# A change to a kernel

A Trainium2 kernel in raw Bass. Each change is traced through the code before it is run; then its result is given, and at the end why.

## The inputs

From the reference program:

~~~python
kernel_name = 'mk_xattn_ffn_d1_seqx_r4_f7fc60'
~~~

The reference program's inputs, by name, type and shape:

~~~text
x: float32 [4, 1024, 256]
ctx_768: float32 [4, 154, 192]
L0_xattn_Wq: float32 [256, 1024]
L0_xattn_Wk: float32 [192, 1024]
L0_xattn_Wv: float32 [192, 1024]
L0_xattn_Wo: float32 [1024, 256]
L0_xattn_bo: float32 [256]
L0_ffn_w_gate: float32 [704, 256]
L0_ffn_w_up: float32 [704, 256]
L0_ffn_w_down: float32 [256, 704]
~~~

## The kernel

This version passes the check below. Parts that the changes do not touch are left out, as marked.

~~~python
from contextlib import ExitStack
import concourse.bass as bass
from concourse import mybir
ALU = mybir.AluOpType
ACT = mybir.ActivationFunctionType
AX_X = mybir.AxisListType.X
F32 = mybir.dt.float32
F32R = mybir.dt.float32r
U32 = mybir.dt.uint32
P = 128
BLOCK = 16
EPS = 1e-5
# ... lines 13 to 15 left out
LEAST_SCALE = 1e-12
def xattn_ffn_kernel(nc: bass.Bass, x, ctx_768, Wq, Wk, Wv, Wo, bo, w_gate, w_up, w_down, out):
    NB, N, C = x.shape
    _, M, CC = ctx_768.shape
    INNER = Wq.shape[1]
    F = w_gate.shape[0]
    D = 64
    H = INNER // D
    SCALE = float(D) ** -0.5
    KT = C // P
    PAIRS = H // 2
    GROUPS = H // 4
    TILES = NB * N // P
# ... lines 29 to 32 left out
    MP = P + REM
    UM = 2 * M
    FT = -(-F // P)
    FP = FT * P
    Q = 4
    QF = F // Q
    QB = QF // BLOCK
# ... lines 40 to 43 left out
    out_rows = out.rearrange("b n c -> (b n) c")
    ctx_rows = ctx_768.rearrange("b m c -> (b m) c")
    with ExitStack() as stack:
        def sb(name, shape, dt=F32):
            return stack.enter_context(nc.sbuf_tensor(name, shape, dt))
        def sem(name):
            return stack.enter_context(nc.semaphore(name))
        ident = sb("ident", [P, P])
# ... lines 52 to 55 left out
        Wq_sb = [sb(f"Wq_{n}", [P, KT, INNER], F32R) for n in ("hi", "lo")]
        ctxT = sb("ctxT", [P, 3, NB * M])
        WGU = sb("WGU", [P, KT, 2, 2, F], F32R)
        WD = sb("WD", [P, FT, 2 * C], F32R)
        K_sb = [sb(f"K_{n}", [P, PAIRS, UM], F32R) for n in ("hi", "lo")]
        VT = sb("VT", [P, PAIRS, 2 * MP])
        B_sb = sb("B_sb", [P, GROUPS * 5, 2 * C], F32R)
        xT = [sb(f"xT_{n}", [P, KT, 2 * P], F32R) for n in ("hi", "lo")]
        q_sb = [sb(f"q_{n}", [P, PAIRS, 2 * P], F32R) for n in ("hi", "lo")]
        xa = [sb(f"xa{i}", [P, C]) for i in range(2)]
        xr = [sb(f"xr{i}", [P, C]) for i in range(2)]
        probs = sb("probs", [P, H, MP])
        pT = [[sb(f"pT_{n}{i}", [P, 3, P], F32R) for n in ("hi", "lo")] for i in range(2)]
# ... lines 69 to 74 left out
        st2, mv2, rs2, nm2 = ln[1]
        pow_arg, minus = small[:, 20:21], small[:, 21:22]
        x1_both = sb("x1_both", [P, 2, C])
        x1 = [x1_both[:, i, :] for i in range(2)]
        y_xn = sb("y_xn", [P, 3 * C])
        y, xn = [y_xn[:, i * C:(i + 1) * C] for i in range(2)], y_xn[:, 2 * C:3 * C]
        scales = sb("scales", [P, 2 * (C + F) // BLOCK])
        cuts = [0, C // BLOCK, 2 * C // BLOCK, (2 * C + F) // BLOCK, 2 * (C + F) // BLOCK]
        xsc, xri, hsc, hri = (scales[:, a:b] for a, b in zip(cuts, cuts[1:]))
        xqT = [sb(f"xqT_{n}", [P, KT, P], F32R) for n in ("hi", "lo")]
        eh = sb("eh", [P, FP])
        gu = sb("gu", [P, 2, QF])
        hn, hc = sb("hn", [P, FP]), sb("hc", [P, F])
        xc = hc[:, 0:C]
        hqT = [sb(f"hqT_{n}", [P, FT, P], F32R) for n in ("hi", "lo")]
        probs_rows = probs[:, :, :].rearrange("p h m -> p (h m)")
        Wq_raw = probs_rows[:, 0:KT * INNER].rearrange("p (k n) -> p k n", k=KT)
        VT_rows = VT[:, :, :].rearrange("p u n -> p (u n)")
        ctx_raw = VT_rows[:, 0:CTX_T * 2 * P].rearrange("p (r c) -> p r c", r=CTX_T)
# ... lines 94 to 104 stand in the diff
            return (ps_s[0], ps_s[1], ps_t, ps_o, ps_o)[r][:, (r == 4) * 2 * P:(r == 4) * 2 * P + 2 * P]
        ld_ctx, ld_w, ld_wkv, ld_wo, ld_bo = (sem(n) for n in ("ld_ctx", "ld_w", "ld_wkv", "ld_wo", "ld_bo"))
        ld_wq = [sem("ld_wq0"), sem("ld_wq1")]
        ld_raw = [sem(f"ld_raw{i}") for i in range(5)]
        ld_xa = [sem("ld_xa0"), sem("ld_xa1")]
        ld_xr = [sem("ld_xr0"), sem("ld_xr1")]
        st_y = [sem("st_y0"), sem("st_y1")]
        pad_p, cpad_v, ident_p, pow_p, kpad_p = (sem(n) for n in ("pad_p", "cpad_v", "ident_p", "pow_p", "kpad_p"))
        pre_mm, pre_ev, wq_hi, wq_lo, ppad_v = (sem(n) for n in ("pre_mm", "pre_ev", "wq_hi", "wq_lo", "ppad_v"))
        raw_v, raw_p, raw_mm, raw_hi, raw_lo = (sem(n) for n in ("raw_v", "raw_p", "raw_mm", "raw_hi", "raw_lo"))
        k_mm, k_hi, k_lo, v_mm, v_ev = (sem(n) for n in ("k_mm", "k_hi", "k_lo", "v_mm", "v_ev"))
        b_mm, b_hi, b_lo = sem("b_mm"), sem("b_hi"), sem("b_lo")
        ln1_v, ln1_p, xln1_a = sem("ln1_v"), sem("ln1_p"), sem("xln1_a")
        xT_mm, xT_hi, xT_lo = sem("xT_mm"), sem("xT_hi"), sem("xT_lo")
        q_mm, q_hi, q_lo = sem("q_mm"), sem("q_hi"), sem("q_lo")
        s_mm, max_v, exp_a, rsum_v, norm_p = (sem(n) for n in ("s_mm", "max_v", "exp_a", "rsum_v", "norm_p"))
        t_mm, pT_hi, pT_lo, o_mm = sem("t_mm"), sem("pT_hi"), sem("pT_lo"), sem("o_mm")
        xr_p, x1_v, ln2_v, ln2_p, xln2_a = (sem(n) for n in ("xr_p", "x1_v", "ln2_v", "ln2_p", "xln2_a"))
        xq_v, xq_p, xqT_mm, xqT_hi, xqT_lo = (sem(n) for n in ("xq_v", "xq_p", "xqT_mm", "xqT_hi", "xqT_lo"))
# ... lines 124 to 133 stand in the diff
            step(1, 1, out_=False)
            step(2, 0)
            step(2, 1)
            with eng.Fori(1, NB) as b:
                step(b * PPB - 1, 0, setup=("v", b))
                step(b * PPB - 1, 1, setup=("k", b))
                step(b * PPB, 0, setup=("roll", b))
                step(b * PPB, 1, setup=("settle", b))
                with eng.Fori(1, PPB - 1) as j:
                    step(b * PPB + j, 0)
                    step(b * PPB + j, 1)
# ... lines 145 to 154 stand in the diff
        def q_unit(t, par, k):
            return q_slots(t, par).get(k)
        JOBS = {
            "start": {0: [("K", 2, "0"), ("K", 3, "1")], 1: [("V", 0, "0"), ("V", 1, "1")],
                      2: [("A", 0, "0"), ("C", 0, "1")], 3: [("D", 0, "0"), ("V", 2, "1")],
                      4: [("V", 3, "0"), ("A", 1, "1")], 5: [("C", 1, "0"), ("A", 2, "1")],
                      6: [("C", 2, "0"), ("D", 1, "q"), ("A", 3, "1")], 7: [("C", 3, "0")]},
            "v": {0: [("V", 0, "0")], 1: [("V", 1, "1")], 3: [("V", 2, "q")], 5: [("V", 3, "q")]},
            "k": {2: [("K", 0, "q")], 4: [("K", 1, "q")], 7: [("K", 2, "0"), ("A", 0, "1")]},
# ... lines 164 to 210 left out
        def parts(ps, n):
            return ps[:, 0:n * P].rearrange("p (k n) -> p k n", n=P)
# ... lines 213 to 234 left out
        def _(sp):
# ... lines 236 to 239 left out
            def load_raw(c):
                into = raw[RAW_IN[c]]
# ... lines 242 to 291 left out
            def store(pair, par):
                t = 2 * pair + par
                sp.wait_ge(y_v, t + 1)
                sp.dma_start(out_rows[bass.ts(t, P), :], y[par]).then_inc(st_y[par], 16)
# ... lines 296 to 312 left out
            with sp.Fori(1, NB - 1) as b:
# ... lines 314 to 322 left out
                sp.wait_ge(k_mm, KV * (b + 1))
# ... lines 324 to 333 left out
            sp.wait_ge(v_mm, KV * (b + 1))
# ... lines 335 to 339 left out
            end = TILES // 2
            residual(end - 2, 0)
            store(end - 4, 0)
            residual(end - 2, 1)
            sp.wait_ge(xT_mm, end)
            load_xa(0, bass.ts(0, P))
            store(end - 4, 1)
            residual(end - 1, 0)
            store(end - 3, 0)
            residual(end - 1, 1)
# ... lines 350 to 357 stand in the diff
        def _(pool):
            pool.memset(ident[:, :], 0.0).then_inc(ident_p, 1)
            pool.wait_ge(ident_p, 1)
            pool.affine_select(out=ident[:, :], in_=ident[:, :], compare_op=ALU.not_equal, fill=1.0,
                               base=0, pattern=[[-1, P]], channel_multiplier=1).then_inc(ident_p, 1)
            for v, value in ((pow_arg, -0.5), (minus, -1.0)):
                pool.memset(v, value).then_inc(pow_p, 1)
            pool.memset(hn[:, F:FP], 0.0).then_inc(pad_p, 1)
            pool.memset(K_sb[0][:, :, :].bitcast(F32), 0.0).then_inc(kpad_p, 1)
            def fp4(v, c, scale, done, before, ready, stages=range(3)):
                b = v.rearrange("p (b k) -> p b k", k=BLOCK)
                for i in stages:
                    if i == 0:
                        pool.wait_ge(*ready)
                        pool.tensor_tensor(v, v, c, ALU.add).then_inc(done, 1)
                    else:
                        pool.wait_ge(done, before + i)
                    if i == 1:
                        pool.tensor_tensor(v, v, c, ALU.subtract).then_inc(done, 1)
                    if i == 2:
                        pool.tensor_tensor(b, b, scale.unsqueeze(2).to_broadcast(list(b.shape)), ALU.mult)\
                            .then_inc(done, 1)
            def rstd(mv, rs, nm, ready, done, before):
                pool.wait_ge(*ready)
                pool.tensor_tensor(rs, rs, mv[:, 1:2], ALU.add).then_inc(done, 1)
                pool.tensor_tensor(nm, mv[:, 0:1], minus, ALU.mult).then_inc(done, 1)
                pool.wait_ge(done, before + 2)
                pool.tensor_tensor(rs, rs, pow_arg, ALU.pow).then_inc(done, 1)
                pool.wait_ge(done, before + 3)
                pool.tensor_tensor(nm, nm, rs, ALU.mult).then_inc(done, 1)
# ... lines 388 to 398 left out
            def normalise(t, u):
                pool.wait_ge(rsum_v, PAIRS * t + u + 1)
                unit = probs[:, 2 * u:2 * u + 2, 0:M]
                pool.tensor_tensor(unit, unit, rsum[:, 2 * u:2 * u + 2].unsqueeze(2)
                                   .to_broadcast([P, 2, M]), ALU.mult).then_inc(norm_p, 1)
            def quantise_hidden(n, stages):
                fp4(hn[:, 0:F], hc[:, :], hsc[:, :], hq_p, 3 * n, (hq_v, 9 * n + 9), stages)
            def step(pair, par, own=True, before=True, gate=True, down=True, out_=True, ahead=True, queries=True,
                     setup=None):
                t = 2 * pair + par
                e, f, d = t - 1, t - 2, t - 3
                for k in range(SLOTS):
                    if before and k == 0:
                        normalise(e, PAIRS - 1)
                    if own and k >= 1:
                        normalise(t, k - 1)
                    if raw_at(t, k, 2) is not None:
                        round_chunk(raw_at(t, k, 2))
                    if own and k == 0:
                        pool.wait_ge(ld_xr[par], 16 * (pair + 1))
                        if isinstance(t, int) and t == 0:
                            pool.wait_ge(ld_bo, 16)
                        pool.tensor_tensor(xr[par][:, :], xr[par][:, :], bo_all[:, :], ALU.add).then_inc(xr_p, 1)
                    if down and 1 <= k < 4:
                        quantise_hidden(d, (k - 1,))
                    if isinstance(t, int) and t == 0 and k == 1:
                        rstd(mv1, rs1, nm1, (ln1_v, 9), ln1_p, 8)
                    if isinstance(t, int) and t == 1 and k == 0:
                        pool.wait_ge(b_mm, B_JOBS)
                        for c in range(DOWN, CHUNKS):
                            pool.memset(raw[RAW_IN[c]][:, F:FP], 0.0).then_inc(pad_p, 1)
                    if isinstance(t, int) and t == 4 and k == 5:
                        pool.wait_ge(raw_mm, RAW_T[CHUNKS])
                        pool.memset(VT[:, :, :], 0.0).then_inc(pad_p, 1)
                    if own and ahead and k == 3:
                        rstd(mv1, rs1, nm1, (ln1_v, 3 * t + 12), ln1_p, 4 * t + 12)
                    if before and k == 4:
                        rstd(mv2, rs2, nm2, (ln2_v, 3 * e + 3), ln2_p, 4 * e)
                    if before and k == 6:
                        pool.wait_ge(xq_v, 6 * e + 4)
                        xb = xn.rearrange("p (b k) -> p b k", k=BLOCK)
                        pool.tensor_tensor(xb, xb, xri[:, :].unsqueeze(2).to_broadcast(list(xb.shape)), ALU.mult)\
# ... lines 441 to 447 stand in the diff
                act.wait_ge(*ready)
                act.activation(dst, src, ACT.Copy).then_inc(done, 1)
            def q_hi_part(pair, u):
                hi_part(q_sb[0][:, u, :], ps_q[:, 0:2 * P], (q_mm, PAIRS * pair + u + 1), q_hi)
            def take_hi(job, b):
                kind, i, bank_ = job
                if kind == "V":
                    act.wait_ge(v_mm, KV * b + i + 1)
                    if i == 0:
                        act.wait_ge(pad_p, 2 if isinstance(b, int) else 5)
                    for s in range(2):
                        h = slice(D * s, D * s + D)
                        ins = act.activation(VT[h, 2 * i:2 * i + 2, s * MP:s * MP + M],
                                             pair_of(BANKS[bank_], M)[h], ACT.Copy)
                    ins.then_inc(v_ev, 1)
                if kind == "K":
# ... lines 464 to 466 left out
                    for s in range(2):
                        h = slice(D * s, D * s + D)
                        ins = act.activation(k_dst(0, i, s), pair_of(BANKS[bank_], M)[h], ACT.Copy)
                    ins.then_inc(k_hi, 1)
# ... lines 471 to 476 left out
            def context(r):
# ... lines 478 to 480 left out
                for half in range(2):
                    h = slice(D * half, D * half + D)
                    ins = act.activation(ctxT[h, 1 + half, cols], ctx_bank(r)[h, P:P + rows], ACT.Copy)
# ... lines 484 to 508 left out
            def weights_hi(t, u):
                if some(PAIRS * t + u - 1):
                    act.wait_ge(o_mm, PAIRS * t + u - 1)
                hi_part(pT[u % 2][0][:, 0:blocks(u), :], parts(ps_t, blocks(u)), (t_mm, PAIRS * t + u + 1), pT_hi)
            def step(pair, par, own=True, before=True, gate=True, down=True, out_=True, ahead=True, queries=True,
# ... lines 514 to 516 left out
                for k in range(SLOTS):
# ... lines 518 to 532 left out
                    if gate and 3 <= k < Q + 3:
                        q = k - 3
                        quarter = slice(q * QF, (q + 1) * QF)
                        if q == 0 and not some(f):
                            act.wait_ge(raw_mm, RAW_T[DOWN])
                        elif q == 0:
                            act.wait_ge(hq_v, 9 * f - 2)
                        act.wait_ge(gu_mm, Q * f + q + 1)
                        act.activation(eh[:, quarter], ps_g[q % 2][:, 0:QF], ACT.Tanh, scale=0.5).then_inc(th_a, 1)
                    if own:
                        act.wait_ge(max_v, PAIRS * t + k + 1)
                        for s in range(2):
                            h = 2 * k + s
                            ins = act.activation(probs[:, h, 0:M], ps_s[k % 2][:, s * M:(s + 1) * M], ACT.Exp,
                                                 bias=negmax[:, h:h + 1], accum_out=sums[:, h:h + 1])
                        ins.then_inc(exp_a, 1)
# ... lines 549 to 552 left out
                    if before and k == 5:
                        act.wait_ge(ln2_p, 4 * e + 4)
                        if some(e):
                            act.wait_ge(xqT_mm, e)
                        act.activation(xn, x1[1 - par], ACT.Identity, bias=nm2[:, :], scale=rs2[:, :])\
                           .then_inc(xln2_a, 1)
                    if turn_at(t, k, 0) is not None:
                        chunk_hi(turn_at(t, k, 0))
                    if down and k == 2:
                        at = pair - 2 + par
                        act.wait_ge(x1_v, d + 1)
# ... lines 564 to 570 stand in the diff
                dve.wait_ge(*ready)
                dve.tensor_tensor(dst, src, hi.bitcast(F32), ALU.subtract).then_inc(done, 1)
            def q_lo_part(pair, u):
                lo_part(q_sb[1][:, u, :], ps_q[:, 0:2 * P], q_sb[0][:, u, :], (q_hi, PAIRS * pair + u + 1), q_lo)
            def take_lo(job, b):
                kind, i, bank_ = job
                if kind == "K":
                    dve.wait_ge(k_hi, KV * b + i + 1)
                    for s in range(2):
                        h = slice(D * s, D * s + D)
                        ins = dve.tensor_tensor(k_dst(1, i, s), pair_of(BANKS[bank_], M)[h],
                                                k_dst(0, i, s).bitcast(F32), ALU.subtract)
                    ins.then_inc(k_lo, 1)
# ... lines 584 to 586 left out
            def stats(src, st, mv, rs, ready, v, before):
                dve.wait_ge(*ready)
                dve.bn_stats(st, src).then_inc(v, 1)
                dve.wait_ge(v, before + 1)
                dve.memset(rs, EPS).then_inc(v, 1)
                dve.bn_aggr(mv, st).then_inc(v, 1)
            def largest(src, am, v):
                dve.tensor_reduce(am, src.rearrange("p (b k) -> p b k", k=BLOCK), AX_X, ALU.max,
                                  apply_absolute_value=True).then_inc(v, 1)
            def fp4_scales(am, sc, ri, v, before):
                dve.wait_ge(v, before + 1)
                dve.tensor_scalar(sc, am, 1.0 / 6.0, LEAST_SCALE, ALU.mult, ALU.max).then_inc(v, 1)
                dve.wait_ge(v, before + 2)
                dve.reciprocal(ri, sc).then_inc(v, 1)
            def scaled(dst, src, ri, v, before):
                b = src.rearrange("p (b k) -> p b k", k=BLOCK)
                dve.wait_ge(v, before + 3)
                dve.scalar_tensor_tensor(dst.rearrange("p (b k) -> p b k", k=BLOCK), b, TIES_DOWN,
                                         ri.unsqueeze(2).to_broadcast(list(b.shape)), ALU.mult, ALU.mult)\
                    .then_inc(v, 1)
            def power(n_, c, ready, v):
                dve.wait_ge(*ready)
                dve.tensor_scalar(c.bitcast(U32), n_.bitcast(U32), EXPONENT, None, ALU.bitwise_and).then_inc(v, 1)
            def rounder(c, v, before):
                dve.wait_ge(v, before + 5)
                dve.tensor_scalar(c, c, STEP, STEP, ALU.mult, ALU.max).then_inc(v, 1)
# ... lines 613 to 656 left out
            def weights_lo(t, u):
                n = blocks(u)
                lo_part(pT[u % 2][1][:, 0:n, :], parts(ps_t, n), pT[u % 2][0][:, 0:n, :],
                        (pT_hi, PAIRS * t + u + 1), pT_lo)
            def invert_sums(t, u):
                dve.wait_ge(exp_a, PAIRS * t + u + 1)
                dve.reciprocal(rsum[:, 2 * u:2 * u + 2], sums[:, 2 * u:2 * u + 2]).then_inc(rsum_v, 1)
# ... lines 664 to 673 left out
            def step(pair, par, own=True, before=True, gate=True, down=True, out_=True, ahead=True, queries=True,
# ... lines 675 to 677 left out
                for k in range(SLOTS):
# ... lines 679 to 734 left out
                    if before and k == 5:
                        dve.wait_ge(xln2_a, e + 1)
                        if some(e):
                            dve.wait_ge(xq_p, 4 * e)
                        largest(xn, xri[:, :], xq_v)
                        fp4_scales(xri[:, :], xsc[:, :], xri[:, :], xq_v, 6 * e)
                        dve.wait_ge(xq_v, 6 * e + 3)
                        dve.tensor_scalar(xri[:, :], xri[:, :], TIES_DOWN, None, ALU.mult).then_inc(xq_v, 1)
                    if before and k == 3:
                        dve.wait_ge(o_mm, PAIRS * (e + 1))
                        dve.wait_ge(xr_p, e + 1)
                        if some(d + 1):
                            dve.wait_ge(y_a, d + 1)
                        elif not some(e):
                            dve.wait_ge(raw_mm, RAW_T[3])
                        dve.tensor_tensor(x1[1 - par], xr[1 - par][:, :], ps_o[:, 0:C], ALU.add).then_inc(x1_v, 1)
                    if gate and 4 <= k < Q + 4:
                        q = k - 4
                        dve.wait_ge(h_v, Q * f + q + 1)
                        largest(eh[:, q * QF:(q + 1) * QF], hri[:, q * QB:(q + 1) * QB], hq_v)
                    if before and k == 6:
                        if down:
                            dve.wait_ge(hq_p, 3 * d + 2)
                        if isinstance(t, int) and t == 1:
                            dve.wait_ge(raw_p, 3 * 6 + 2)
                        power(xn, xc, (xq_p, 4 * e + 1), xq_v)
                        rounder(xc, xq_v, 6 * e)
                    if gate and k == 7:
# ... lines 763 to 769 stand in the diff
            def m_free(otherwise, mine):
                wait = (m_before[0] if isinstance(mine[1], int) else None) or otherwise
# ... lines 772 to 780 stand in the diff
                for k in range(KT):
                    for i in range(2):
                        ins = pe.transpose(ps_m[:, (2 * k + i) * P:(2 * k + i + 1) * P],
                                           xa[i][:, k * P:(k + 1) * P], ident[:, :])
                ins.then_inc(xT_mm, 1)
            held = {}
            def free(name):
                if name in held:
                    pe.wait_ge(*held.pop(name))
            def project(ps, w, half, i, b, done):
                for n in range(2):
# ... lines 792 to 794 left out
                    ins = pe.matmul(ps[:, n * M:(n + 1) * M], Wkv_sb[:, cols], ctxT[:, 1 + half, bass.ts(b, M)],
                                    start=False, stop=True)
                ins.then_inc(done, 1)
            def b_block(ps, block):
                u, at = block // 5 * 2, block % 5 * P
# ... lines 800 to 802 left out
                for u, at, row, rows in pieces:
                    ins = pe.matmul(ps[row:row + rows, :], VT[:, u, at:at + rows], Wo_sb[:, u, :],
                                    start=True, stop=True)
                return ins
            def make(job, b):
                kind, i, bank_ = job
                free(bank_)
                ps = BANKS[bank_]
# ... lines 811 to 820 left out
                if kind in ("A", "C", "D"):
# ... lines 822 to 824 left out
                    for n, block in enumerate(b_blocks(kind, i)):
                        ins = b_block(ps[:, n * C:(n + 1) * C], block)
                    ins.then_inc(b_mm, 1)
                held[bank_] = job_done(kind, i, b)
            def q_product(pair, u):
# ... lines 830 to 837 left out
                for i, (w, x_, k) in enumerate(terms):
                    ins = pe.matmul(ps_q[:, 0:2 * P], Wq_sb[w][:, k, u * P:(u + 1) * P], xT[x_][:, k, :],
# ... lines 840 to 842 left out
            def context_transposes():
                for r in range(CTX_T):
                    rows = min(P, NB * M - r * P)
                    for k in range(2):
                        ins = pe.transpose(ctx_bank(r)[:, k * P:k * P + rows], ctx_raw[0:rows, r, k * P:(k + 1) * P],
# ... lines 848 to 868 left out
            def scores(t, pair, par, u, setup):
# ... lines 870 to 875 left out
                for i, (a, b) in enumerate(terms):
                    ins = pe.matmul(ps_s[u % 2][:, 0:UM], q_sb[a][:, u, par * P:(par + 1) * P], K_sb[b][:, u, :],
                                    start=(i == 0), stop=(i == len(terms) - 1))
                ins.then_inc(s_mm, 1)
            def turn_probs(t, u):
                pe.wait_ge(norm_p, PAIRS * t + u + 1)
                if some(PAIRS * t + u):
                    pe.wait_ge(pT_lo, PAIRS * t + u)
                for j in range(blocks(u)):
                    at = b_at(u, j) * P
                    ins = pe.transpose(ps_t[:, j * P:(j + 1) * P], probs_rows[:, at:at + P], ident[:, :])
                ins.then_inc(t_mm, 1)
            def attend(t, u, setup):
                pe.wait_ge(pT_lo, PAIRS * t + u + 1)
                if u == 0 and some(t):
                    pe.wait_ge(x1_v, t)
                if setup and setup[0] in ("start", "roll", "settle"):
                    pe.wait_ge(b_lo, B_JOBS * setup[1] + B_NEED[u])
                for j in range(blocks(u)):
                    w = B_sb[:, b_at(u, j), :]
                    hi, lo = pT[u % 2]
                    first, last = u == 0 and j == 0, u == PAIRS - 1 and j == blocks(u) - 1
                    pe.matmul(ps_o[:, 0:C], lo[:, j, :], w[:, 0:C], start=first, stop=False)
                    pe.matmul(ps_o[:, 0:C], hi[:, j, :], w[:, C:2 * C], start=False, stop=False)
                    ins = pe.matmul(ps_o[:, 0:C], hi[:, j, :], w[:, 0:C], start=False, stop=last)
                ins.then_inc(o_mm, 1)
            def gate_up(f, q):
                free(str(q % 2))
                if q == 0:
                    pe.wait_ge(xqT_lo, f + 1)
                if some(Q * f + q - 1):
# ... lines 907 to 916 stand in the diff
                m_free(otherwise, (y_v, d + 1))
# ... lines 918 to 930 stand in the diff
                e, f, d = t - 1, t - 2, t - 3
                kind = setup[0] if setup else None
                for k in range(SLOTS):
                    if own:
                        scores(t, pair, par, k, setup)
                    if before and k < 4:
                        attend(e, k + PAIRS - 4, setup if kind == "settle" else None)
                    if own and k >= 4:
                        attend(t, k - 4, setup if kind in ("start", "roll") else None)
                    if before and k < 2:
                        turn_probs(e, k + PAIRS - 2)
                    if own and k >= 2:
                        turn_probs(t, k - 2)
                    if gate and k == 1:
                        pe.wait_ge(xq_p, 4 * f + 4)
                        m_free((y_v, d), (xqT_lo, f + 1))
                        transposes(xn, KT, xqT_mm)
                    if down and k in (4, 5):
                        r = k - 4
                        if r == 0:
                            pe.wait_ge(hq_p, 3 * d + 3)
# ... lines 952 to 959 left out
                    if down and k == 7:
                        down_product(d, (xT_lo, pair + 2) if par == 0 else (hqT_lo, 2 * d + 2))
                    if own and queries and q_unit(t, par, k) is not None:
                        q_product(pair + par, q_unit(t, par, k))
                    if kind == "v" and k < 2:
                        pe.wait_ge(h_v, Q * f)
                    if kind == "k" and k == 7 or kind == "roll" and k >= 6:
                        pe.wait_ge(h_v, Q * f + (Q if k == 7 else Q - 1))
                    if kind in ("v", "k", "start", "roll"):
                        made = [u + 1 for at, u in q_slots(t, par).items() if at <= k]
                        if made and any(job[2] == "q" for job in jobs_at(setup, k)):
                            pe.wait_ge(q_lo, PAIRS * (pair + par) + max(made))
                    for job in jobs_at(setup, k):
# ... lines 973 to 979 stand in the diff
_OUTS = [((4, 1024, 256), 'float32')]
def kernel(**inputs):
    import numpy as _np
    import concourse.bacc as _bacc
    from concourse import mybir as _mybir
    from concourse.bass_utils import run_bass_kernel_spmd as _run
    nc = _bacc.Bacc("TRN2", target_bir_lowering=False, num_devices=1)
    arrays, args = {}, []
    for name in _INS:
        a = _np.ascontiguousarray(inputs[name])
        arrays[f"in_{name}_dram"] = a
        args.append(nc.dram_tensor(f"in_{name}_dram", a.shape, _mybir.dt.from_np(a.dtype), kind="ExternalInput").ap())
    for i, (shape, dtype) in enumerate(_OUTS):
# ... lines 993 to 997 left out
~~~

## The check

Each version is built for the chip and then run in the instruction-level simulator with its race detector on. The run must end, and the outputs must be finite and agree with the reference within bounds. A version can fail by a data race, a semaphore race, a deadlock, NaN or inf, wrong values, a read of memory that it has not written, or a refusal by the build. The simulator fills memory that was never written with NaN and refuses most reads of bytes that still belong to an earlier tile.

## Change 1, to the kernel above

~~~diff
--- before.py
+++ after.py
@@ -94,11 +94,19 @@
         RAW_IN = [0, 1, 2, 0, 1, 0, 3, 4]
         raw = [eh[:, :], y_xn[:, :], x1_both[:, :, :].rearrange("p i n -> p (i n)"), VT_rows[:, 0:FP], VT_rows[:, FP:2 * FP]]
         raw_c, raw_s = [hc, hn], [hsc[:, :], gu[:, 0, 0:F // BLOCK]]
+        T, S, R = TILES - 1, TILES - 2, TILES - 3
+        ehT, hnT, hcT = (probs_rows[:, i * FP:(i + 1) * FP] for i in range(3))
+        hscT, hriT = (probs_rows[:, 3 * FP + i * F // BLOCK:3 * FP + (i + 1) * F // BLOCK] for i in range(2))
+        hqTT = [q_sb[i][:, 0:3, :].rearrange("p u n -> p (u n)").rearrange("p (j n) -> p j n", n=P) for i in range(2)]
+        H_PARTS = [(0, 2 * P), (2 * P, 4 * P), (4 * P, F)]
+        H_QUARTER = [1, 2, 3]
         def bank(name):
             return stack.enter_context(nc.psum_tensor(name, [P, 512], F32))
         ps_t, ps_q, ps_o, ps_m = (bank(n) for n in ("ps_t", "ps_q", "ps_o", "ps_m"))
         ps_s = [bank("ps_s0"), bank("ps_s1")]
         ps_g = [bank("ps_g0"), bank("ps_g1")]
+        ps_gT = ps_s + ps_g
+        ps_hT = [ps_q[:, 0:2 * P], ps_q[:, 2 * P:4 * P], ps_s[0][:, 0:2 * P]]
         BANKS = {"q": ps_q, "0": ps_g[0], "1": ps_g[1]}
         FIRST_K = "01"
         def ctx_bank(r):
@@ -124,10 +132,12 @@
         gu_mm, th_a, silu_v, h_v = (sem(n) for n in ("gu_mm", "th_a", "silu_v", "h_v"))
         hq_v, hq_p, hqT_mm, hqT_hi, hqT_lo = (sem(n) for n in ("hq_v", "hq_p", "hqT_mm", "hqT_hi", "hqT_lo"))
         d_mm, y_a, y_v = sem("d_mm"), sem("y_a"), sem("y_v")
+        am_v, hs_v, hr_v, hr_p, hd_v = (sem(n) for n in ("am_v", "hs_v", "hr_v", "hr_p", "hd_v"))
+        hT_mm, hT_hi, hT_lo = sem("hT_mm"), sem("hT_hi"), sem("hT_lo")
         block = stack.enter_context(nc.Block())
         def some(count):
             return not isinstance(count, int) or count > 0
-        def schedule(eng, step):
+        def schedule(eng, step, finish):
             step(0, 0, before=False, gate=False, down=False, out_=False, setup=("start", 0))
             step(0, 1, gate=False, down=False, out_=False, setup=("settle", 0))
             step(1, 0, down=False, out_=False)
@@ -145,10 +155,7 @@
             end = TILES // 2
             step(end - 1, 0, ahead=False)
             step(end - 1, 1, ahead=False, queries=False)
-            step(end, 0, own=False)
-            step(end, 1, own=False, before=False)
-            step(end + 1, 0, own=False, before=False, gate=False)
-            step(end + 1, 1, own=False, before=False, gate=False, down=False)
+            finish()
         Q_SLOTS = [{0: 4, 1: 5, 2: 6, 4: 7}, {0: 0, 1: 1, 3: 2, 6: 3}]
         def q_slots(t, par):
             return {k: k + 2 for k in range(PAIRS - 2)} if isinstance(t, int) and t == 0 else Q_SLOTS[par]
@@ -350,8 +357,9 @@
             store(end - 3, 1)
             for par in range(2):
                 store(end - 2, par)
-            for par in range(2):
-                store(end - 1, par)
+            for t in (S, T):
+                sp.wait_ge(y_v, t + 1)
+                sp.dma_start(out_rows[bass.ts(t, P), :], x1[t % 2]).then_inc(st_y[t % 2], 16)
             for par in range(2):
                 sp.wait_ge(st_y[par], 16 * end)
         @block.gpsimd
@@ -441,7 +449,15 @@
                             .then_inc(xq_p, 1)
                     if before and k == 7:
                         fp4(xn, xc, xsc[:, :], xq_p, 4 * e + 1, (xq_v, 6 * e + 6))
-            schedule(pool, step)
+            def finish():
+                normalise(T, PAIRS - 1)
+                quantise_hidden(R, (0, 1))
+                rstd(mv2, rs2, nm2, (ln2_v, 3 * T + 3), ln2_p, 4 * T)
+                quantise_hidden(R, (2,))
+                quantise_hidden(S, range(3))
+                for i, (a, b) in enumerate(H_PARTS[:2]):
+                    fp4(hnT[:, a:b], hcT[:, a:b], hscT[:, a // BLOCK:b // BLOCK], hr_p, 3 * i, (hr_v, 3 * i + 3))
+            schedule(pool, step, finish)
         @block.scalar
         def _(act):
             def hi_part(dst, src, ready, done):
@@ -564,7 +580,35 @@
                         if some(at):
                             act.wait_ge(st_y[1 - par], 16 * at)
                         act.activation(y[1 - par], x1[1 - par], ACT.Copy).then_inc(y_a, 1)
-            schedule(act, step)
+            def tanh_gate(n, q, eh_, bank_):
+                quarter = slice(q * QF, (q + 1) * QF)
+                act.wait_ge(gu_mm, Q * n + q + 1)
+                act.activation(eh_[:, quarter], bank_[:, 0:QF], ACT.Tanh, scale=0.5).then_inc(th_a, 1)
+            def finish():
+                for u in range(PAIRS - 3, PAIRS):
+                    weights_hi(T, u)
+                hi_part(xqT[0][:, :, :], parts(ps_m, KT), (xqT_mm, S + 1), xqT_hi)
+                act.wait_ge(x1_v, R + 1)
+                act.wait_ge(st_y[R % 2], 16 * (R // 2))
+                act.activation(y[R % 2], x1[R % 2], ACT.Copy).then_inc(y_a, 1)
+                act.wait_ge(hq_v, 9 * R + 7)
+                for q in range(2):
+                    tanh_gate(S, q, eh, ps_g[q % 2])
+                act.wait_ge(ln2_p, 4 * T + 4)
+                act.wait_ge(xqT_mm, T)
+                act.activation(xn, x1[T % 2], ACT.Identity, bias=nm2[:, :], scale=rs2[:, :]).then_inc(xln2_a, 1)
+                for q in range(2, Q):
+                    tanh_gate(S, q, eh, ps_g[q % 2])
+                for r in range(2):
+                    hi_part(hqT[0][:, 3 * r:3 * r + 3, :], parts(ps_m, 3), (hqT_mm, 2 * R + r + 1), hqT_hi)
+                hi_part(xqT[0][:, :, :], parts(ps_q, KT), (xqT_mm, T + 1), xqT_hi)
+                for q in range(Q):
+                    tanh_gate(T, q, ehT, ps_gT[q])
+                for r in range(2):
+                    hi_part(hqT[0][:, 3 * r:3 * r + 3, :], parts(ps_t, 3), (hqT_mm, 2 * S + r + 1), hqT_hi)
+                for i in range(3):
+                    hi_part(hqTT[0][:, 2 * i:2 * i + 2, :], parts(ps_hT[i], 2), (hT_mm, i + 1), hT_hi)
+            schedule(act, step, finish)
         @block.vector
         def _(dve):
             def lo_part(dst, src, hi, ready, done):
@@ -763,7 +807,114 @@
                         if some(f):
                             dve.wait_ge(hq_p, 3 * f)
                         fp4_scales(hri[:, :], hsc[:, :], hri[:, :], hq_v, 9 * f + 3)
-            schedule(dve, step)
+            def gate_by_up(n, q, eh_, bank_):
+                quarter = slice(q * QF, (q + 1) * QF)
+                dve.wait_ge(th_a, Q * n + q + 1)
+                dve.scalar_tensor_tensor(gu[:, q % 2, :], eh_[:, quarter], 1.0, bank_[:, 0:QF],
+                                         ALU.add, ALU.mult).then_inc(silu_v, 1)
+                dve.wait_ge(silu_v, Q * n + q + 1)
+                dve.scalar_tensor_tensor(eh_[:, quarter], bank_[:, QF:2 * QF], 0.5, gu[:, q % 2, :],
+                                         ALU.mult, ALU.mult).then_inc(h_v, 1)
+            def largest_of(n, q, eh_, ri, v):
+                dve.wait_ge(h_v, Q * n + q + 1)
+                largest(eh_[:, q * QF:(q + 1) * QF], ri[:, q * QB:(q + 1) * QB], v)
+            def round_fp4(v, c, scale, ready, done, before):
+                b = v.rearrange("p (b k) -> p b k", k=BLOCK)
+                dve.wait_ge(*ready)
+                dve.tensor_tensor(v, v, c, ALU.add).then_inc(done, 1)
+                dve.wait_ge(done, before + 1)
+                dve.tensor_tensor(v, v, c, ALU.subtract).then_inc(done, 1)
+                dve.wait_ge(done, before + 2)
+                dve.tensor_tensor(b, b, scale.unsqueeze(2).to_broadcast(list(b.shape)), ALU.mult).then_inc(done, 1)
+            def hidden_lo(n, r, bank_):
+                lo_part(hqT[1][:, 3 * r:3 * r + 3, :], parts(bank_, 3), hqT[0][:, 3 * r:3 * r + 3, :],
+                        (hqT_hi, 2 * n + r + 1), hqT_lo)
+            def hidden_part(i):
+                a, b = H_PARTS[i]
+                ba, bb = a // BLOCK, b // BLOCK
+                dve.wait_ge(am_v, H_QUARTER[i] + 1)
+                dve.tensor_scalar(hscT[:, ba:bb], hriT[:, ba:bb], 1.0 / 6.0, LEAST_SCALE, ALU.mult, ALU.max)\
+                   .then_inc(hs_v, 1)
+                dve.wait_ge(hs_v, 2 * i + 1)
+                dve.reciprocal(hriT[:, ba:bb], hscT[:, ba:bb]).then_inc(hs_v, 1)
+                dve.wait_ge(hs_v, 2 * i + 2)
+                scaled(hnT[:, a:b], ehT[:, a:b], hriT[:, ba:bb], hr_v, 3 * (i - 1))
+                power(hnT[:, a:b], hcT[:, a:b], (hr_v, 3 * i + 1), hr_v)
+                rounder(hcT[:, a:b], hr_v, 3 * (i - 1))
+                if i == 2:
+                    round_fp4(hnT[:, a:b], hcT[:, a:b], hscT[:, ba:bb], (hr_v, 3 * i + 3), hd_v, 0)
+            def hidden_part_lo(i):
+                lo_part(hqTT[1][:, 2 * i:2 * i + 2, :], parts(ps_hT[i], 2), hqTT[0][:, 2 * i:2 * i + 2, :],
+                        (hT_hi, i + 1), hT_lo)
+            def add_y(n, bank_):
+                dve.wait_ge(d_mm, n + 1)
+                dve.tensor_tensor(x1[n % 2], x1[n % 2], bank_[:, 0:C], ALU.add).then_inc(y_v, 1)
+            def finish():
+                invert_sums(T, PAIRS - 1)
+                weights_lo(T, PAIRS - 3)
+                for n in (R - 1,):
+                    dve.wait_ge(d_mm, n + 1)
+                    dve.wait_ge(y_a, n + 1)
+                    dve.tensor_tensor(y[n % 2], y[n % 2], ps_m[:, 0:C], ALU.add).then_inc(y_v, 1)
+                dve.wait_ge(hqT_mm, 2 * R)
+                scaled(hn[:, 0:F], eh[:, 0:F], hri[:, :], hq_v, 9 * R + 3)
+                weights_lo(T, PAIRS - 2)
+                dve.wait_ge(xq_p, 4 * S + 4)
+                power(hn[:, 0:F], hc[:, :], (hq_v, 9 * R + 7), hq_v)
+                rounder(hc[:, :], hq_v, 9 * R + 3)
+                weights_lo(T, PAIRS - 1)
+                lo_part(xqT[1][:, :, :], parts(ps_m, KT), xqT[0][:, :, :], (xqT_hi, S + 1), xqT_lo)
+                dve.wait_ge(o_mm, PAIRS * (T + 1))
+                dve.wait_ge(xr_p, T + 1)
+                dve.wait_ge(y_a, R)
+                dve.tensor_tensor(x1[T % 2], xr[T % 2][:, :], ps_o[:, 0:C], ALU.add).then_inc(x1_v, 1)
+                dve.wait_ge(xln2_a, T)
+                stats(x1[T % 2], st2, mv2, rs2, (x1_v, T + 1), ln2_v, 3 * T)
+                for q in range(2):
+                    gate_by_up(S, q, eh, ps_g[q % 2])
+                largest_of(S, 0, eh, hri, hq_v)
+                dve.wait_ge(xln2_a, T + 1)
+                dve.wait_ge(xq_p, 4 * T)
+                largest(xn, xri[:, :], xq_v)
+                fp4_scales(xri[:, :], xsc[:, :], xri[:, :], xq_v, 6 * T)
+                scaled(xn, xn, xri[:, :], xq_v, 6 * T)
+                dve.wait_ge(hq_p, 3 * R + 2)
+                power(xn, xc, (xq_v, 6 * T + 4), xq_v)
+                rounder(xc, xq_v, 6 * T)
+                round_fp4(xn, xc, xsc[:, :], (xq_v, 6 * T + 6), xq_v, 6 * T + 6)
+                gate_by_up(S, 2, eh, ps_g[0])
+                lo_part(xqT[1][:, :, :], parts(ps_q, KT), xqT[0][:, :, :], (xqT_hi, T + 1), xqT_lo)
+                gate_by_up(S, 3, eh, ps_g[1])
+                for q in range(1, Q):
+                    largest_of(S, q, eh, hri, hq_v)
+                dve.wait_ge(hq_p, 3 * S)
+                fp4_scales(hri[:, :], hsc[:, :], hri[:, :], hq_v, 9 * S + 3)
+                hidden_lo(R, 0, ps_m)
+                dve.wait_ge(hqT_mm, 2 * S)
+                scaled(hn[:, 0:F], eh[:, 0:F], hri[:, :], hq_v, 9 * S + 3)
+                power(hn[:, 0:F], hc[:, :], (hq_v, 9 * S + 7), hq_v)
+                rounder(hc[:, :], hq_v, 9 * S + 3)
+                hidden_lo(R, 1, ps_m)
+                for q in range(2):
+                    gate_by_up(T, q, ehT, ps_gT[q])
+                    largest_of(T, q, ehT, hriT, am_v)
+                hidden_part(0)
+                gate_by_up(T, 2, ehT, ps_gT[2])
+                largest_of(T, 2, ehT, hriT, am_v)
+                hidden_part(1)
+                gate_by_up(T, 3, ehT, ps_gT[3])
+                largest_of(T, 3, ehT, hriT, am_v)
+                dve.wait_ge(d_mm, R + 1)
+                dve.wait_ge(y_a, R + 1)
+                dve.tensor_tensor(y[R % 2], y[R % 2], ps_m[:, 0:C], ALU.add).then_inc(y_v, 1)
+                hidden_part(2)
+                for r in range(2):
+                    hidden_lo(S, r, ps_t)
+                for i in range(3):
+                    hidden_part_lo(i)
+                add_y(S, ps_m)
+                add_y(T, ps_s[1])
+            schedule(dve, step, finish)
         @block.tensor
         def _(pe):
             m_before = [None]
@@ -772,9 +923,9 @@
                 if wait:
                     pe.wait_ge(*wait)
                 m_before[0] = mine if isinstance(mine[1], int) else None
-            def transposes(src, n, done, at=0):
+            def transposes(src, n, done, into=ps_m):
                 for j in range(n):
-                    ins = pe.transpose(ps_m[:, (at + j) * P:(at + j + 1) * P], src[:, j * P:(j + 1) * P], ident[:, :])
+                    ins = pe.transpose(into[:, j * P:(j + 1) * P], src[:, j * P:(j + 1) * P], ident[:, :])
                 if done is not None:
                     ins.then_inc(done, 1)
             def both_transposes():
@@ -907,10 +1058,12 @@
                     pe.wait_ge(h_v, Q * f + q - 1)
                 if isinstance(f, int) and f == 0:
                     pe.wait_ge(raw_lo, RAW_T[-(-(q + 1) * QF // P)])
+                gate_terms(ps_g[q % 2], q)
+            def gate_terms(ps, q):
                 hi, lo = xqT
                 terms = [(x_, a, k) for k in range(KT) for x_, a in ((hi, 0), (hi, 1), (lo, 0))]
                 for i, (x_, a, k) in enumerate(terms):
-                    ins = pe.matmul(ps_g[q % 2][:, 0:2 * QF], x_[:, k, :], WGU[:, k, a, :, q * QF:(q + 1) * QF],
+                    ins = pe.matmul(ps[:, 0:2 * QF], x_[:, k, :], WGU[:, k, a, :, q * QF:(q + 1) * QF],
                                     start=(i == 0), stop=(i == len(terms) - 1))
                 ins.then_inc(gu_mm, 1)
             def down_product(d, otherwise):
@@ -918,13 +1071,14 @@
                 pe.wait_ge(hqT_lo, 2 * d + 2)
                 if isinstance(d, int) and d == 0:
                     pe.wait_ge(raw_lo, RAW_T[CHUNKS])
-                hi, lo = hqT
-                for j in range(FT):
+                down_terms(ps_m, *hqT, range(FT)).then_inc(d_mm, 1)
+            def down_terms(ps, hi, lo, blocks_):
+                for j in blocks_:
                     w = WD[:, j, :]
-                    pe.matmul(ps_m[:, 0:C], lo[:, j, :], w[:, 0:C], start=(j == 0), stop=False)
-                    pe.matmul(ps_m[:, 0:C], hi[:, j, :], w[:, C:2 * C], start=False, stop=False)
-                    ins = pe.matmul(ps_m[:, 0:C], hi[:, j, :], w[:, 0:C], start=False, stop=(j == FT - 1))
-                ins.then_inc(d_mm, 1)
+                    pe.matmul(ps[:, 0:C], lo[:, j, :], w[:, 0:C], start=(j == 0), stop=False)
+                    pe.matmul(ps[:, 0:C], hi[:, j, :], w[:, C:2 * C], start=False, stop=False)
+                    ins = pe.matmul(ps[:, 0:C], hi[:, j, :], w[:, 0:C], start=False, stop=(j == FT - 1))
+                return ins
             def step(pair, par, own=True, before=True, gate=True, down=True, out_=True, ahead=True, queries=True,
                      setup=None):
                 t = 2 * pair + par
@@ -973,7 +1127,58 @@
                         make(job, setup[1])
                     if turn_at(t, k, 0) is not None:
                         chunk_transposes(turn_at(t, k, 0))
-            schedule(pe, step)
+            def finish():
+                attend(T, PAIRS - 4, None)
+                turn_probs(T, PAIRS - 2)
+                attend(T, PAIRS - 3, None)
+                turn_probs(T, PAIRS - 1)
+                pe.wait_ge(xq_p, 4 * S + 4)
+                m_free((y_v, R), (xqT_lo, S + 1))
+                transposes(xn, KT, xqT_mm)
+                attend(T, PAIRS - 2, None)
+                attend(T, PAIRS - 1, None)
+                for q in range(Q):
+                    gate_up(S, q)
+                for r in range(2):
+                    if r == 0:
+                        pe.wait_ge(hq_p, 3 * R + 3)
+                    m_free(None, (hqT_lo, 2 * R + r + 1))
+                    transposes(hn[:, 3 * r * P:3 * (r + 1) * P], 3, hqT_mm)
+                    if r == 0:
+                        pe.wait_ge(xq_v, 6 * T + 9)
+                        pe.wait_ge(q_lo, PAIRS * TILES // 2)
+                        transposes(xn, KT, xqT_mm, ps_q)
+                pe.wait_ge(xqT_lo, T + 1)
+                pe.wait_ge(exp_a, PAIRS * TILES)
+                for q in range(Q):
+                    if q >= 2:
+                        pe.wait_ge(h_v, Q * S + q + 1)
+                    gate_terms(ps_gT[q], q)
+                down_product(R, None)
+                pe.wait_ge(pT_lo, PAIRS * TILES)
+                pe.wait_ge(hq_p, 3 * S + 3)
+                for r in range(2):
+                    if r == 1:
+                        pe.wait_ge(hqT_lo, 2 * S + 1)
+                    transposes(hn[:, 3 * r * P:3 * (r + 1) * P], 3, hqT_mm, ps_t)
+                for i, (a, b) in enumerate(H_PARTS):
+                    if i == 0:
+                        pe.wait_ge(xqT_lo, T + 1)
+                    if i < 2:
+                        pe.wait_ge(hr_p, 3 * i + 3)
+                    else:
+                        pe.wait_ge(h_v, Q * T + 1)
+                        pe.wait_ge(hd_v, 3)
+                    transposes(hnT[:, a:a + 2 * P], 2, hT_mm, ps_hT[i])
+                m_free(None, (y_v, S + 1))
+                pe.wait_ge(hqT_lo, 2 * S + 2)
+                down_terms(ps_m, *hqT, range(FT)).then_inc(d_mm, 1)
+                pe.wait_ge(h_v, Q * T + 2)
+                for i in range(3):
+                    pe.wait_ge(hT_lo, i + 1)
+                    ins = down_terms(ps_s[1], *hqTT, range(2 * i, 2 * i + 2))
+                ins.then_inc(d_mm, 1)
+            schedule(pe, step, finish)
             assert m_before[0] is not None
 _INS = ['x', 'ctx_768', 'L0_xattn_Wq', 'L0_xattn_Wk', 'L0_xattn_Wv', 'L0_xattn_Wo', 'L0_xattn_bo',
         'L0_ffn_w_gate', 'L0_ffn_w_up', 'L0_ffn_w_down']
~~~

### Trace

1. Hunks in order.
 - Constants: `T, S, R`; views `ehT, hnT, hcT, hscT, hriT` on `probs_rows`; `hqTT` on `q_sb`; `ps_gT = ps_s + ps_g`; `ps_hT` on `ps_q` and `ps_s[0]`.
 - Semaphores `am_v, hs_v, hr_v, hr_p, hd_v, hT_mm, hT_hi, hT_lo`; `schedule` calls `finish()` instead of four trailing steps.
 - Sync: the last two stores read `x1[t % 2]`, on `y_v` and `st_y`.
 - Pool `finish`: last normalise, hidden quantise of R and S, two parts for T.
 - Scalar `finish`: hi parts, `y_a` copy of R, tanh for S and T.
 - Vector `finish`: y of R-1 and R, x1 and xn of T, hidden of S and T, `add_y`.
 - PE: `into=` for transposes, `gate_terms`, `down_terms`, and `finish`.

2. Sizes. `out` is 4 x 1024 x 256, so C = 256, KT = 2, TILES = 32, T = 31, S = 30, R = 29, end = 16. Attends at `k + PAIRS - 4` and `k - 4` over the slots fit PAIRS = SLOTS = 8. Six hidden blocks give FP = 768. Five blocks of 128 per four heads fit MP = 160, making `probs_rows` 2560 columns. The three T tiles end at 2304, and two scale rows of at most 48 columns end by 2400, so they fit.

3. Is T's hidden data written over live probabilities? Tanh of T waits `gu_mm, Q*n+q+1`, signalled by PE after `turn_probs(T, PAIRS - 1)`. The Trainium skill's TensorE page has MATMULs start and complete in program order, so the transposes have read `probs` already. The third transpose also reads `hnT[:, F:FP]`, which holds older probability-buffer contents; `raw[RAW_IN[c]][:, F:FP]` is zeroed for the down chunks, so the matching weights are zero. Finite leftovers contribute nothing.

4. Is `hqTT` written while scores still read `q_sb`? `hi_part(hqTT[0]...)` waits `hT_mm`, incremented after all scores on PE; the lo part follows `hT_hi`. Both are ordered.

5. Are T's gate banks free? `ps_s` is guarded by `pe.wait_ge(exp_a, PAIRS * TILES)` = 256. `ps_g[0]` and `ps_g[1]` are guarded by `h_v` 4S+3 and 4S+4, after the gate-by-up reads. Closed.

6. Counts for xn of T: largest gives 6T+1, scales 6T+3, scaled 6T+4, power 6T+5, rounder 6T+6, rounding 6T+9. PE waits `xq_v, 6 * T + 9`. These agree.

7. Which tile's x1 does the T residual overwrite? `x1[T % 2]` is `x1[1]`, which held tile R = 29. Scalar reads it in `act.activation(y[R % 2], x1[R % 2], ACT.Copy).then_inc(y_a, 1)`. The first `y_a` increment is at `down` with d = 0, and `dve.wait_ge(y_a, n + 1)` precedes each use of tile n's copy. Hence `y_a` = 29 means tile 28 is copied, and tile 29 makes it 30.
 The removed step at t = 32 had d = 29 and waited `y_a, d + 1` = 30. The new line is `dve.wait_ge(y_a, R)` = 29, one short.

8. Does another wait cover it? Before the x1 write, Vector waits `pT_hi` up to 256, `xqT_hi, S + 1`, `o_mm` 256, `xr_p` 32, `xq_p`, `d_mm` 29 and `hqT_mm` 58. On Scalar, `weights_hi(T, 5..7)` and the `xqT` hi part of S all stand before the copy of R, so `pT_hi` and `xqT_hi` can fire with the copy not yet issued. `o_mm` 256 needs `pT_lo`, from the same earlier work. PE's `m_free((y_v, R), ...)` concerns y of tile 28 at most. Pool waits for nothing that Scalar makes after the copy before its `xr_p`. Scalar's own extra wait on `st_y[1]` could even hold the copy back. The read of `x1[1]` by Scalar and its write by Vector are therefore unordered: a data race, and if the write wins, tile 29's output is wrong.

9. Output stores: `y_v` becomes 29, 30, 31, 32 for tiles 28 to 31. `st_y[0]` and `st_y[1]` each receive 16 stores, matching `16 * end`. Tile S stays in `x1[0]` until `add_y(S)`. Closed.

10. Do the engines' orders agree around xqT of T? PE: `hqT` transposes of R with r = 0, then xn of T into `ps_q`, then r = 1. At r = 1 `m_before` is `(hqT_lo, 2R+1)`, so PE waits 59. That comes from `hidden_lo(R, 0, ps_m)`, which Vector places after `lo_part(xqT[1]... (xqT_hi, T + 1))`. Scalar makes `xqT_hi` T+1 only after both `hqT` hi parts of R, the second waiting `hqT_mm` 2R+2 = 60. That is PE's r = 1.
 The cycle is PE on `hqT_lo` 59, Vector on `xqT_hi` 32, Scalar on `hqT_mm` 60, PE. No other printed instruction raises these, so the end of the kernel also hangs.

11. Remaining places: `scaled(hn...)` for S waits `hqT_mm, 2 * S`, after R's transposes; `fp4_scales` for S waits `hq_p, 3 * S`, after Pool has used `hsc`. `power(xn, xc, ...)` waits `hq_p, 3 * R + 2`, after Pool's last read of `hc`. All close.

12. Ranking. Two faults stand. The unordered pair on `x1[1]` lies before the cycle in both engines' programs: Vector writes x1 of T ahead of `lo_part` for T, and Scalar copies R ahead of tanh of S. Both accesses execute before the three engines can block. A detector that judges by ordering should report the race first. If it does not report that pair, the run should stop in the cycle of step 10. The forecast is a failure by data race, with deadlock the close alternative.

Verdict before the run: it fails with a data race (chance of passing: 3 in 100).

### Result

The version failed with a data race.

~~~text
RaceCondition: Single-core race (core 0)
WRITE(x1_both) without proper synchronization with prior op READ(x1_both) which is Activation instruction #1348, but this WRITE is only synchronized with Activation instructions through #1347.
Prior Instruction I-3193 : ACT Activation wait:S[st_y1]>=224 out=[dt.float32@y_xn_set+256:[[768, 128], [1, 256]]] in=[dt.float32@x1_both_set+256:[[512, 128], [1, 256]], 0, 1, 0] func=ActivationFunctionType.Copy  update:S[y_a]++1
Current Instruction I-5789 : DVE TensorTensor wait:S[y_a]>=29 out=[dt.float32@x1_both_set+256:[[512, 128], [1, 256]]] in=[dt.float32@xr1_set:[[256, 128], [1, 256]], dt.float32@ps_o_set:[[512, 128], [1, 256]]] op=AluOpType.add  update:S[x1_v]++1
~~~

## Trying a fix

Steps 7 and 8 found this: I-3193 is Scalar's copy of tile R from `x1_both` (#1348, behind `st_y1` 224), I-5789 Vector's write with `y_a` 29. The wait must supply 30. Step 10's cycle is also mended, on Scalar, to match PE's order.

~~~diff
--- before.py
+++ after.py
@@ -602,5 +602,6 @@
                 for r in range(2):
                     hi_part(hqT[0][:, 3 * r:3 * r + 3, :], parts(ps_m, 3), (hqT_mm, 2 * R + r + 1), hqT_hi)
-                hi_part(xqT[0][:, :, :], parts(ps_q, KT), (xqT_mm, T + 1), xqT_hi)
+                    if r == 0:
+                        hi_part(xqT[0][:, :, :], parts(ps_q, KT), (xqT_mm, T + 1), xqT_hi)
                 for q in range(Q):
                     tanh_gate(T, q, ehT, ps_gT[q])
@@ -867,5 +868,5 @@
                 dve.wait_ge(o_mm, PAIRS * (T + 1))
                 dve.wait_ge(xr_p, T + 1)
-                dve.wait_ge(y_a, R)
+                dve.wait_ge(y_a, R + 1)
                 dve.tensor_tensor(x1[T % 2], xr[T % 2][:, :], ps_o[:, 0:C], ALU.add).then_inc(x1_v, 1)
                 dve.wait_ge(xln2_a, T)
~~~

`y_a` 30 orders Scalar's read before the write, and nothing Scalar needs up to that copy comes after Vector's wait. With `xqT_hi` 32 made before Scalar waits for `hqT_mm` 60, Vector reaches `hidden_lo(R, 0, ps_m)` and PE gets `hqT_lo` 59. No increment is added. The remaining risk is a fault in the long `finish` that the race hid, such as shared PSUM banks or left-out lines; the counts checked agree, so a pass is likely. Chance of passing: 83 in 100.

The patched version failed with a data race.

~~~text
PsumBankConflict: PSUM bank conflict (core 0): Activation READ(ps_q) and the earlier PE WRITE(ps_q) both use PSUM bank 1, partitions 0-31, and nothing orders them: the earlier instruction is PE instruction #5992 and engine Activation is only synchronized with PE instructions through #5990. Two engines may not access one 2048-byte PSUM bank within the same 32-partition quadrant at the same time, reads included and whether or not their bytes overlap (here partitions 0-127 on PE and 0-127 on Activation): the bank is one single-ported RAM per partition and the hardware does not arbitrate. On trn2 the NEFF runs to completion and NRT reports TRAINIUM_NC_ERROR_TYPE_PSUM_COLLISION (NRT_EXEC_COMPLETED_WITH_ERR, code 1004), a colliding read can return corrupted data and a colliding Activation or DVE write is mostly dropped; measured for every pairing of a PE write, an Activation read or write and a DVE read or write in one block, clean across quadrants and across banks. Order the two with a semaphore wait, or put them on different banks. (neuron-cc's scheduler fences such pairs, in a pass conc
~~~

### A second try, on top of the first

The race on `x1_both` is gone, and no cycle stopped Scalar before its late read of `ps_q`; another fault that the first one hid now shows. `ps_hT` puts parts 0 and 1 in the two halves of one bank, `ps_q`. PE signals part 0 with `hT_mm` 1 and goes on to part 1 after `hr_p` 6, without waiting for part 0's readers. Each part is two transposes, so #5990 is likely the last of part 0 and #5992 of part 1. Scalar, reading part 0 after `hT_mm` 1, is ordered only with the former. A repair needs a wait or another bank. `ps_o` serves: its last reader, Vector's add into x1 of T, precedes `xq_v` 6T+9, which PE awaits. The other shared banks in `finish` have waits.

~~~diff
--- before.py
+++ after.py
@@ -107,5 +107,5 @@
         ps_g = [bank("ps_g0"), bank("ps_g1")]
         ps_gT = ps_s + ps_g
-        ps_hT = [ps_q[:, 0:2 * P], ps_q[:, 2 * P:4 * P], ps_s[0][:, 0:2 * P]]
+        ps_hT = [ps_q[:, 0:2 * P], ps_o[:, 0:2 * P], ps_s[0][:, 0:2 * P]]
         BANKS = {"q": ps_q, "0": ps_g[0], "1": ps_g[1]}
         FIRST_K = "01"
~~~

Each of the three parts now has its own bank: `ps_q` guarded by `xqT_lo` 32, `ps_o` by `xq_v` 6T+9, `ps_s[0]` by `h_v` 4T+1. Widths stay at 256 columns and no count changes, so no new cycle can arise. Only the last lo parts, the two down products and `add_y` follow. Their waits `hT_lo`, `y_v` 31 and `d_mm` agree; a wrong value in the split hidden blocks is the chief risk left. Chance of passing: 87 in 100.

The patched version passed the check.

The pass confirms that the waits and the separate banks close both reported faults; the patched version was not run on a chip. It cures them and keeps the hand-written ending. The `y_a` wait restores only an order that the old step also kept. The swap on Scalar was not tested alone, so no run shows that it was needed. One forecast says "Only the last lo parts" follow; the hi parts and the last two stores do too. Its `y_v` 31 is not a wait of the instructions it names: PE waits for `y_v` 30 before the down product of S, and Sync's store of S waits for 31.

## Why change 1 failed

The rule for the first fault is in the Trainium skill's overview: engines synchronise only through semaphores, and unsynchronised access is a real hazard. Before the change, `dve.wait_ge(y_a, d + 1)` protected the half of `x1_both`.

On a chip, a copy delayed by `st_y1` would take tile 31's values into tile 29's output. That outcome is not run.

The second fault's rule is in the second message and the skill's PSUM page: two engines may not access one bank and quadrant at once, even at disjoint columns.

The trace in hindsight. The forecast was right. Step 7 decided it with "one short", and step 8 found no other ordering.

Step 10's cycle recounts correctly, but no run shows it, because the first run stopped at the race. The patched version breaks it on Scalar by taking the `xqT` hi part of T between the two `hqT` hi parts of R.

The trace missed one place, so "Two faults stand" in step 12 counts one too few. `ps_hT` put parts 0 and 1 in the single bank `ps_q`, and PE's second part waits only `hr_p`, so it may write while Scalar or Vector reads the first. The second run reported this for Scalar's read, and a separate bank cured it.

Step 3's zero weights rested partly on left-out lines. The first result settles the doubt in step 12 about which fault is reported first.

To carry over. When the last trips of a pipelined loop are rewritten by hand, substitute the concrete tile into every old wait, such as `d + 1` with d = 29, and compare it with the new constant, above all where a double buffer is reused. Check PSUM by bank as well: two column halves of one bank in the same 32-partition quadrant need an order between their engines.
